# First full raw-Bass version of the two-layer GNN with residual layer norms: a dense pass over all nodes interleaved with three edge passes

A Trainium2 kernel in raw Bass, reviewed for correctness before it was run.

## The reference

~~~python
import numpy as np
import jax
import jax.numpy as jnp
def _softmax(x, axis=-1):
    return jax.nn.softmax(x, axis=axis)
def _gelu(x):
    return jax.nn.gelu(x, approximate=True)
def _silu(x):
    return jax.nn.silu(x)
def _sigmoid(x):
    return jax.nn.sigmoid(x)
def _layernorm(x, axis=-1, eps=1e-05):
    m = jnp.mean(x, axis=axis, keepdims=True)
    v = jnp.var(x, axis=axis, keepdims=True)
    return (x - m) / jnp.sqrt(v + eps)
def _scatter_add(tgt, idx, src, axis=0):
    return tgt.at[idx].add(src)
def _segment_sum(src, seg, n):
    return jax.ops.segment_sum(src, seg, n)
kernel_name = 'mk_gnn_resnorm_d2_gnn_r64_6d0bc6'
def setup_inputs(seed: int=0):
    np.random.seed(seed)
    _w = jnp.asarray
    def _rec_inputs():
        import jax
        import jax.numpy as jnp
        _gk = jax.random.key(seed)
        x = -0.0002928 + 1 * jax.random.normal(jax.random.fold_in(_gk, 1), (100000, 64), jnp.float32)
        src = jax.random.randint(jax.random.fold_in(_gk, 2), (25000,), 0, 100000, jnp.int32)
        dst = jax.random.randint(jax.random.fold_in(_gk, 3), (25000,), 0, 100000, jnp.int32)
        _o = jnp.argsort(dst, stable=True)
        src = src[_o]
        dst = dst[_o]
        edge_attr_32 = 0.000189758 + 1.00013 * jax.random.normal(jax.random.fold_in(_gk, 11), (25000, 32), jnp.float32)
        edge_weight = jax.random.uniform(jax.random.fold_in(_gk, 13), (25000,), jnp.float32, 0.0, 0.999999)
        edge_weight_n2 = jax.random.uniform(jax.random.fold_in(_gk, 14), (25000,), jnp.float32, 0.0, 0.999999)
        return (x, src, dst, edge_attr_32, edge_weight, edge_weight_n2)
    x, src, dst, edge_attr_32, edge_weight, edge_weight_n2 = _rec_inputs()
    def _L0_gnn_setup():
        import jax, jax.numpy as jnp
        import numpy as np
        N, E, D_IN, D_OUT = (1024, 16384, 64, 64)
        EPS = 1e-08
        key = jax.random.key(seed)
        ks = jax.random.split(key, 8)
        h = jax.random.normal(ks[0], (N, D_IN), dtype=jnp.float32)
        edge_index = jax.random.randint(ks[1], (2, E), 0, N, dtype=jnp.int64 if jax.config.jax_enable_x64 else jnp.int32)
        adj_v = jax.random.uniform(ks[2], (E,), dtype=jnp.float32)
        deg_v = jax.random.uniform(ks[3], (E,), dtype=jnp.float32)
        W = jax.random.normal(ks[4], (D_IN, D_OUT), dtype=jnp.float32) / np.sqrt(D_IN)
        b = jax.random.normal(ks[5], (D_OUT,), dtype=jnp.float32) * 0.01
        deg_coeff = jnp.array([0.5, 0.0], dtype=jnp.float32)
        coeff_param = jnp.zeros((3,), dtype=jnp.float32)
        scale_param = 2.0 * jnp.ones((1,), dtype=jnp.float32)
        return {'h': h, 'edge_index': edge_index, 'adj_v': adj_v, 'deg_v': deg_v, 'W': W, 'b': b, 'deg_coeff': deg_coeff, 'coeff_param': coeff_param, 'scale_param': scale_param}
    _L0_gnn_all = _L0_gnn_setup()
    _L0_gnn_in = {k: v for k, v in _L0_gnn_all.items() if k in ('W', 'b', 'deg_coeff', 'coeff_param', 'scale_param')}
    del _L0_gnn_all
    def _L1_gnn_setup():
        import jax, jax.numpy as jnp
        import numpy as np
        N_NODES = 100000
        N_EDGES = 25000
        NODE_DIM = 64
        EDGE_DIM = 32
        HIDDEN = 64
        key = jax.random.key(seed)
        ks = jax.random.split(key, 12)
        def lin(k, out_d, in_d):
            bound = 1.0 / np.sqrt(in_d)
            kw, kb = jax.random.split(k)
            W = jax.random.uniform(kw, (out_d, in_d), jnp.float32, -bound, bound)
            b = jax.random.uniform(kb, (out_d,), jnp.float32, -bound, bound)
            return (W, b)
        x = jax.random.normal(ks[0], (N_NODES, NODE_DIM), jnp.float32)
        edge_index = jax.random.randint(ks[1], (2, N_EDGES), 0, N_NODES, jnp.int64)
        edge_feat = jax.random.normal(ks[2], (N_EDGES, EDGE_DIM), jnp.float32)
        We1, be1 = lin(ks[3], HIDDEN, NODE_DIM * 2 + EDGE_DIM)
        We2, be2 = lin(ks[4], HIDDEN, HIDDEN)
        Wn1, bn1 = lin(ks[5], HIDDEN, NODE_DIM + HIDDEN)
        Wn2, bn2 = lin(ks[6], HIDDEN, HIDDEN)
        return {'x': x, 'edge_index': edge_index, 'edge_feat': edge_feat, 'We1': We1, 'be1': be1, 'We2': We2, 'be2': be2, 'Wn1': Wn1, 'bn1': bn1, 'Wn2': Wn2, 'bn2': bn2}
    _L1_gnn_all = _L1_gnn_setup()
    _L1_gnn_in = {k: v for k, v in _L1_gnn_all.items() if k in ('We1', 'be1', 'We2', 'be2', 'Wn1', 'bn1', 'Wn2', 'bn2')}
    del _L1_gnn_all
    return {'x': x, 'src': src, 'dst': dst, 'edge_attr_32': edge_attr_32, 'edge_weight': edge_weight, 'edge_weight_n2': edge_weight_n2, 'L0_gnn_W': _L0_gnn_in['W'], 'L0_gnn_b': _L0_gnn_in['b'], 'L0_gnn_deg_coeff': _L0_gnn_in['deg_coeff'], 'L0_gnn_coeff_param': _L0_gnn_in['coeff_param'], 'L0_gnn_scale_param': _L0_gnn_in['scale_param'], 'L1_gnn_We1': _L1_gnn_in['We1'], 'L1_gnn_be1': _L1_gnn_in['be1'], 'L1_gnn_We2': _L1_gnn_in['We2'], 'L1_gnn_be2': _L1_gnn_in['be2'], 'L1_gnn_Wn1': _L1_gnn_in['Wn1'], 'L1_gnn_bn1': _L1_gnn_in['bn1'], 'L1_gnn_Wn2': _L1_gnn_in['Wn2'], 'L1_gnn_bn2': _L1_gnn_in['bn2']}
def reference(x, src, dst, edge_attr_32, edge_weight, edge_weight_n2, L0_gnn_W, L0_gnn_b, L0_gnn_deg_coeff, L0_gnn_coeff_param, L0_gnn_scale_param, L1_gnn_We1, L1_gnn_be1, L1_gnn_We2, L1_gnn_be2, L1_gnn_Wn1, L1_gnn_bn1, L1_gnn_Wn2, L1_gnn_bn2):
    import jax
    import jax.numpy as jnp
    def _L0_gnn_ref(h, edge_index, adj_v, deg_v, W, b, deg_coeff, coeff_param, scale_param):
        import jax, jax.numpy as jnp
        import numpy as np
        N, E, D_IN, D_OUT = (1024, 16384, 64, 64)
        EPS = 1e-08
        n_nodes = h.shape[0]
        Wh = h @ W + b
        row, col = (edge_index[0], edge_index[1])
        sc = jax.nn.softplus(deg_coeff[0] * deg_v + deg_coeff[1])
        Wr = Wh[row]
        Wc = Wh[col]
        dot = jnp.sum(Wr * Wc, axis=-1)
        nr = jnp.sqrt(jnp.sum(Wr * Wr, axis=-1))
        nc = jnp.sqrt(jnp.sum(Wc * Wc, axis=-1))
        sim = dot / jnp.maximum(nr * nc, EPS)
        sim_pos = jax.nn.relu(sim)
        sim_neg = -jax.nn.relu(-sim)
        no_diag = (row != col).astype(Wh.dtype)
        base = adj_v * sc * no_diag
        prop_pos = jax.ops.segment_sum((base * sim_pos)[:, None] * Wc, row, num_segments=n_nodes)
        prop_neg = jax.ops.segment_sum((base * sim_neg)[:, None] * Wc, row, num_segments=n_nodes)
        coeff = jax.nn.softmax(coeff_param)
        scale = jax.nn.softplus(scale_param)
        return scale * (coeff[0] * prop_pos + coeff[1] * prop_neg + coeff[2] * Wh)
    def _L1_gnn_ref(x, edge_index, edge_feat, We1, be1, We2, be2, Wn1, bn1, Wn2, bn2):
        import jax, jax.numpy as jnp
        import numpy as np
        N_NODES = 100000
        N_EDGES = 25000
        NODE_DIM = 64
        EDGE_DIM = 32
        HIDDEN = 64
        row, col = (edge_index[0], edge_index[1])
        m_input = jnp.concatenate([x[row], x[col], edge_feat], axis=-1)
        h = jax.nn.silu(m_input @ We1.T + be1)
        m_ij = jax.nn.silu(h @ We2.T + be2)
        agg = jax.ops.segment_sum(m_ij, row, num_segments=x.shape[0])
        h2 = jax.nn.silu(jnp.concatenate([x, agg], axis=-1) @ Wn1.T + bn1)
        return h2 @ Wn2.T + bn2
    edge_index = jnp.stack([src, dst])
    x = _layernorm(x + _L0_gnn_ref(x, edge_index, edge_weight, edge_weight_n2, L0_gnn_W, L0_gnn_b, L0_gnn_deg_coeff, L0_gnn_coeff_param, L0_gnn_scale_param), axis=-1)
    x = _layernorm(x + _L1_gnn_ref(x, edge_index, edge_attr_32, L1_gnn_We1, L1_gnn_be1, L1_gnn_We2, L1_gnn_be2, L1_gnn_Wn1, L1_gnn_bn1, L1_gnn_Wn2, L1_gnn_bn2), axis=-1)
    return x
_drawn_inputs = setup_inputs
def setup_inputs(seed=0):
    import zlib
    import numpy as np
    out = dict(_drawn_inputs(seed))
    spreads = {'L0_gnn_coeff_param': (0.0, 0.1)}
    factors = {'edge_attr_32': 8.0,
     'edge_weight': 5.346,
     'edge_weight_n2': 8.0,
     'L0_gnn_b': 7.852,
     'L0_gnn_deg_coeff': 8.0,
     'L1_gnn_We1': 8.0,
     'L1_gnn_be1': 41.218,
     'L1_gnn_We2': 8.0,
     'L1_gnn_be2': 64.0,
     'L1_gnn_bn1': 3.562}
    for name, (base, spread) in spreads.items():
        noise = np.random.default_rng([zlib.crc32(name.encode()), seed]).standard_normal(out[name].shape)
        drawn = base * np.exp(spread * noise) if base else spread * noise
        out[name] = jnp.asarray(drawn.astype(out[name].dtype))
    for name, factor in factors.items():
        out[name] = (out[name] * factor).astype(out[name].dtype)
    return out
~~~

## The kernel

A first version; none has passed the check yet.

The kernel computes every node densely as if it had no edges, in 98 chunks of 1024 rows. It interleaves this with two edge passes that gather node rows, merge messages of equal source by a matmul against an equality matrix, and scatter-add them into DRAM tables. A third edge pass recomputes the rows that are edge sources and scatters them over the dense output. Centred weights make each layer norm a sum of squares, a Newton reciprocal root and one multiply, and all five engines are ordered by hand-placed semaphores.

~~~python
import concourse.bass as bass
from concourse import mybir
from contextlib import ExitStack
F32 = mybir.dt.float32
I32 = mybir.dt.int32
ALU = mybir.AluOpType
ACT = mybir.ActivationFunctionType
AXX = mybir.AxisListType.X
class Chain:
    def __init__(self, eng, sem, start=0):
        self.eng, self.sem, self.start, self.n = eng, sem, start, 0
    def step(self, ins):
        ins.then_inc(self.sem, 1)
        self.n += 1
        self.eng.wait_ge(self.sem, self.start + self.n)
        self.eng.nop(nofuse=True)
def wait(eng, sem, value):
    eng.wait_ge(sem, value)
    eng.nop(nofuse=True)
def gnn(nc, x, src, dst, edge_attr, edge_w, edge_w2, W, b, deg_coeff, coeff_param, scale_param,
        We1, be1, We2, be2, Wn1, bn1, Wn2, bn2, out):
    N, F = x.shape
    E, EF = edge_attr.shape
    P = 128
    T = -(-E // P)
    G = 4
    GROUPS = T // G
    assert T == GROUPS * G
    FULL = E // T
    REST = E - FULL * T
    assert FULL == P - 1
    TRASH = N
    R = 8
    CH = P * R
    HALF = GROUPS
    B_STEP = -(-(N - CH - HALF * CH) // (HALF - 1))
    B0 = N - CH - (HALF - 1) * B_STEP
    assert B0 <= HALF * CH and B_STEP <= CH
    EPS_LN, EPS_SIM = 1e-5, 1e-8
    S1, S2, S3, S4, S5, S6 = (slice(k * P, (k + 1) * P) for k in range(6))
    sums = nc.dram_tensor("prop_sums", [N + P, F], F32, kind="Internal").ap()
    aggs = nc.dram_tensor("message_sums", [N + P, F], F32, kind="Internal").ap()
    src_rows = nc.dram_tensor("src_rows", [T, P], F32, kind="Internal").ap()
    ctx = ExitStack()
    with ctx:
        def sb(name, shape, dt=F32):
            return ctx.enter_context(nc.sbuf_tensor(name, shape, dt))
        def ps(name):
            return ctx.enter_context(nc.psum_tensor(name, [P, 512], F32))
        def sem(name):
            return ctx.enter_context(nc.semaphore(name))
        ident = sb("ident", [P, P])
        lower = sb("lower", [P, P])
        ones = sb("ones", [1, P])
        lane = sb("lane", [P, 1])
        stage = sb("stage", [P, 9, P])
        wt = sb("wt", [P, 9, P])
        w2x = sb("w2x", [P, F])
        wmean = sb("wmean", [P, 1])
        w2c = sb("w2c", [P, F])
        w2z = sb("w2z", [P, F])
        wh_w = sb("wh_w", [P, P])
        wc_w = sb("wc_w", [P, F])
        z_w = sb("z_w", [P, P])
        n2_w = sb("n2_w", [P, P])
        brow = sb("brow", [P, F])
        brow_c = sb("brow_c", [P, F])
        zrow = sb("zrow", [P, F])
        be2_row = sb("be2_row", [P, F])
        bn2_row = sb("bn2_row", [P, F])
        bn2_c = sb("bn2_c", [P, F])
        zrow8 = sb("zrow8", [1, R, F])
        n2row8 = sb("n2row8", [1, R, F])
        rmean = sb("rmean", [P, 3])
        be1_col = sb("be1_col", [F, 1])
        bn1_col = sb("bn1_col", [P, 1])
        par = sb("par", [P, 6])
        pe_ = sb("par_e", [P, 8])
        cs = sb("cs", [P, 3])
        src_i = sb("src_i", [P, T], I32)
        dst_i = sb("dst_i", [P, T], I32)
        src_f = sb("src_f", [P, T])
        dst_f = sb("dst_f", [P, T])
        base = sb("base", [P, T])
        ew = sb("ew", [P, T])
        ew2 = sb("ew2", [P, T])
        tmp_a = sb("tmp_a", [P, T])
        tmp_b = sb("tmp_b", [P, T])
        gat_idx = sb("gat_idx", [P, T, 2], I32)
        off_trash = sb("off_trash", [P, T])
        sct_idx = sb("sct_idx", [P, T], I32)
        ef = sb("ef", [P, T, EF])
        srct = sb("srct", [P, 2, P])
        y_all = sb("y_all", [P, T, 2 * F])
        gi = sb("gi", [P, G, 2], I32)
        si = sb("si", [P, G], I32)
        xg = sb("xg", [P, G, 2 * F])
        xt = sb("xt", [P, G * P])
        efg = sb("efg", [P, P])
        eft = sb("eft", [P, P])
        ht = sb("ht", [F, G * P])
        srcb = sb("srcb", [P, G, P])
        same = sb("same", [P, G, P])
        before = sb("before", [P, G, P])
        wh = sb("wh", [P, G, 2 * F])
        whc = sb("whc", [P, G, F])
        sq = sb("sq", [P, G, 2 * F])
        prod = sb("prod", [P, G, F])
        n2 = sb("n2", [P, G, 2])
        nn = sb("nn", [P, G])
        dot = sb("dot", [P, G])
        sc1 = sb("sc1", [P, G])
        sc2 = sb("sc2", [P, G])
        cnt = sb("cnt", [P, G])
        msg = sb("msg", [P, G, F])
        sm = sb("sm", [P, G, F])
        rs = sb("rs", [P, 2 * G])
        var = sb("var", [P, 2 * G])
        tmps = sb("tmps", [P, 2 * G])
        vard = sb("vard", [P, R])
        tmpd = sb("tmpd", [P, R])
        xd = sb("xd", [P, R * F])
        xdt = sb("xdt", [P, R * F])
        sqd = sb("sqd", [P, R * F])
        rsd = sb("rsd", [P, R])
        x1d = sb("x1d", [P, R * F])
        hd = sb("hd", [P, R * F])
        vd = sb("vd", [P, R * F])
        od = sb("od", [P, R * F])
        ZW = (N + P) * F // P
        ZC = next(c for c in range(16, 200) if ZW % c == 0)
        zero = sb("zero", [P, ZW // ZC])
        p_t, p_b, p_w, p_z, p_s, p_d, p_e, p_f = (ps(n) for n in
                                                  ("p_t", "p_b", "p_w", "p_z", "p_s", "p_d", "p_e", "p_f"))
        xdt_k = [xdt[:, s] for s in (S1, S2, S3, S4)]
        pads_set = sem("pads_set"); zero_set = sem("zero_set"); consts_set = sem("consts_set")
        edges_in = sem("edges_in"); weights_in = sem("weights_in"); params_in = sem("params_in")
        tables_zero = sem("tables_zero"); ef_in = sem("ef_in")
        wt_ps = sem("wt_ps"); wt_set = sem("wt_set"); weights_set = sem("weights_set")
        srct_ps = sem("srct_ps"); srct_set = sem("srct_set"); src_rows_out = sem("src_rows_out")
        exps = sem("exps"); exp_in = sem("exp_in"); idx_set = sem("idx_set"); src_f_set = sem("src_f_set")
        dve_chain = sem("dve_chain"); pool_chain = sem("pool_chain")
        xd_in = sem("xd_in"); xd_t = sem("xd_t"); xdt_set = sem("xdt_set"); zd_ps = sem("zd_ps")
        sqd_set = sem("sqd_set"); x1d_set = sem("x1d_set"); x1d_t = sem("x1d_t"); x1dt_set = sem("x1dt_set")
        hd_ps = sem("hd_ps"); hd_set = sem("hd_set"); od_ps = sem("od_ps"); vd_set = sem("vd_set")
        sqd2_set = sem("sqd2_set"); od_set = sem("od_set"); od_out = sem("od_out"); dense_chain = sem("dense_chain")
        a_xg = [sem(f"a_xg{j}") for j in range(G)]
        a_srcb = sem("a_srcb"); a_xt_ps = sem("a_xt_ps"); a_xt = sem("a_xt"); a_wh_ps = sem("a_wh_ps")
        a_wh = sem("a_wh"); a_sq = sem("a_sq"); a_y = sem("a_y"); a_msg = sem("a_msg"); a_sum_ps = sem("a_sum_ps")
        a_sum = sem("a_sum"); a_acc = sem("a_acc"); a_same = sem("a_same")
        a_chain = sem("a_chain"); a_idx = sem("a_idx"); a_pool = sem("a_pool")
        b_pg = [sem(f"b_pg{j}") for j in range(G)]
        b_ef = sem("b_ef"); b_srcb = sem("b_srcb"); b_v = sem("b_v"); b_sq = sem("b_sq"); b_x1 = sem("b_x1"); b_xt_ps = sem("b_xt_ps")
        b_xt = sem("b_xt"); b_h_ps = sem("b_h_ps"); b_h = sem("b_h"); b_m_ps = sem("b_m_ps"); b_m0 = sem("b_m0")
        b_m = sem("b_m"); b_same = sem("b_same"); b_sum_ps = sem("b_sum_ps"); b_sum = sem("b_sum"); b_acc = sem("b_acc")
        b_chain = sem("b_chain"); b_pool = sem("b_pool")
        c_ag = [sem(f"c_ag{j}") for j in range(G)]
        c_x1 = sem("c_x1"); c_xt_ps = sem("c_xt_ps"); c_xt = sem("c_xt"); c_h_ps = sem("c_h_ps"); c_h = sem("c_h")
        c_o_ps = sem("c_o_ps"); c_v = sem("c_v"); c_sq = sem("c_sq"); c_out = sem("c_out"); c_sct = sem("c_sct")
        c_chain = sem("c_chain"); c_pool = sem("c_pool")
        def per_edge(a):
            return a[0:FULL * T].rearrange("(p t) -> p t", t=T), a[FULL * T:E].rearrange("(a t) -> a t", a=1)
        def row(a, n=P):
            return a.rearrange("(a f) -> a f", a=1).to_broadcast([n, a.shape[0]])
        N_EDGE = 8
        N_WEIGHT = 22
        block = ctx.enter_context(nc.Block())
        @block.sync
        def _(sp):
            sp.wait_ge(pads_set, 1)
            for a, t in ((src, src_i), (dst, dst_i), (edge_w, ew), (edge_w2, ew2)):
                whole, rest = per_edge(a)
                sp.dma_start(t[0:FULL, :], whole).then_inc(edges_in, 16)
                sp.dma_start(t[FULL:P, 0:REST], rest).then_inc(edges_in, 16)
            sp.dma_start(par[:, 0:3], row(coeff_param)).then_inc(params_in, 16)
            sp.dma_start(par[:, 3:4], row(scale_param)).then_inc(params_in, 16)
            sp.dma_start(par[:, 4:6], row(deg_coeff)).then_inc(params_in, 16)
            loads = [(w2x[0:F, :], W), (w2x[F:P, :], W), (stage[0:F, 0, :], We1[:, 0:P])]
            loads += [(stage[0:F, 1 + j, EF * j:EF * (j + 1)], We1[:, P:P + EF]) for j in range(G)]
            loads += [(stage[0:F, 5, 0:F], We2), (stage[0:F, 6, :], Wn1),
                      (stage[0:F, 7, 0:F], Wn1[:, 0:F]), (stage[F:P, 7, F:P], Wn1[:, 0:F]),
                      (stage[0:F, 8, 0:F], Wn2), (stage[F:P, 8, F:P], Wn2),
                      (brow[:, :], row(b)), (be2_row[:, :], row(be2)), (bn2_row[:, :], row(bn2)),
                      (be1_col[:, :], be1.rearrange("(f a) -> f a", a=1)),
                      (bn1_col[0:F, :], bn1.rearrange("(f a) -> f a", a=1)),
                      (bn1_col[F:P, :], bn1.rearrange("(f a) -> f a", a=1))]
            sp.wait_ge(zero_set, 2)
            for to, of in loads:
                sp.dma_start(to, of).then_inc(weights_in, 16)
            assert len(loads) == N_WEIGHT - 3
            for table in (sums, aggs):
                sp.dma_start(table.rearrange("n f -> (n f)").rearrange("(p c w) -> p c w", p=P, c=ZC),
                             zero[:, :].unsqueeze(1).to_broadcast([P, ZC, ZW // ZC])).then_inc(tables_zero, 16)
            sp.dma_start(ef[0:FULL, :, :], edge_attr[0:FULL * T, :].rearrange("(p t) f -> p t f", t=T)).then_inc(ef_in, 16)
            sp.dma_start(ef[FULL:P, 0:REST, :], edge_attr[FULL * T:E, :].rearrange("(a t) f -> a t f", a=1)).then_inc(ef_in, 16)
            sp.wait_ge(srct_set, 1)
            sp.dma_start(src_rows[0:P, :], srct[:, 0, :]).then_inc(src_rows_out, 16)
            sp.dma_start(src_rows[P:T, :], srct[0:T - P, 1, :]).then_inc(src_rows_out, 16)
            sp.wait_ge(src_rows_out, 32)
            def chunk(a, r0):
                return a[bass.ds(r0, CH), :].rearrange("(p r) f -> p (r f)", r=R)
            def load_srcb(i, sem_in):
                sp.dma_start(srcb[:, :, :].rearrange("p g e -> p (g e)"),
                             src_rows[bass.ds(i * G, G), :].rearrange("(a g) e -> a (g e)", a=1)
                             .to_broadcast([P, G * P])).then_inc(sem_in, 16)
            def store(d, r0):
                wait(sp, od_set, d + 1)
                sp.dma_start(chunk(out, r0), od[:, :]).then_inc(od_out, 16)
            sp.dma_start(xd[:, :], chunk(x, 0)).then_inc(xd_in, 16)
            with sp.Fori(0, HALF) as i:
                wait(sp, a_same, i)
                load_srcb(i, a_srcb)
                wait(sp, xd_t, i + 1)
                sp.dma_start(xd[:, :], chunk(x, (i + 1) * CH)).then_inc(xd_in, 16)
                store(i, i * CH)
                wait(sp, od_out, 16 * (i + 1))
            sp.wait_ge(xd_in, 16 * (HALF + 1))
            sp.dma_start(xd[:, :], chunk(x, B0)).then_inc(xd_in, 16)
            sp.wait_ge(a_same, GROUPS)
            with sp.Fori(0, HALF - 1) as i:
                wait(sp, b_same, i)
                load_srcb(i, b_srcb)
                wait(sp, xd_t, i + HALF + 1)
                sp.dma_start(xd[:, :], chunk(x, (i + 1) * B_STEP + B0)).then_inc(xd_in, 16)
                store(i + HALF, i * B_STEP + B0)
                wait(sp, od_out, 16 * (i + HALF + 1))
            sp.wait_ge(b_same, GROUPS - 1)
            load_srcb(GROUPS - 1, b_srcb)
            store(2 * HALF - 1, (HALF - 1) * B_STEP + B0)
            sp.wait_ge(od_out, 16 * 2 * HALF)
        @block.gpsimd
        def _(pool):
            ch = Chain(pool, pool_chain)
            ch.step(nc.gpsimd.memset(ident[:, :], 0.0))
            ch.step(nc.gpsimd.affine_select(out=ident[:, :], in_=ident[:, :], compare_op=ALU.not_equal, fill=1.0,
                                            base=0, pattern=[[-1, P]], channel_multiplier=1))
            ch.step(nc.gpsimd.memset(lower[:, :], 1.0))
            ch.step(nc.gpsimd.affine_select(out=lower[:, :], in_=lower[:, :], compare_op=ALU.is_gt, fill=0.0,
                                            base=0, pattern=[[-1, P]], channel_multiplier=1))
            ch.step(nc.gpsimd.iota(lane[:, :], pattern=[[0, 1]], base=N, channel_multiplier=1,
                                   allow_small_or_imprecise_dtypes=True))
            nc.gpsimd.memset(ones[:, :], 1.0).then_inc(consts_set, 1)
            def gather(to, table, index, done):
                nc.gpsimd.indirect_dma_start(to, None, table, bass.IndirectOffsetOnAxis(ap=index, axis=0))\
                    .then_inc(done, 16)
            def gathers(i, table, ready, free, done, halves, pool_sem, start):
                ch = Chain(pool, pool_sem, start)
                ch.step(nc.gpsimd.tensor_copy(gi[:, :, :], gat_idx[:, bass.ds(i * G, G), :]))
                wait(pool, free, i)
                for j in range(G):
                    for h in halves:
                        gather(xg[:, j, (h if len(halves) > 1 else 1) * F:(h if len(halves) > 1 else 1) * F + F],
                               table, gi[:, j, h:h + 1], done[j])
            def adds(i, table, ready, acc, pool_sem, start):
                ch = Chain(pool, pool_sem, start)
                wait(pool, acc, 16 * G * i)
                ch.step(nc.gpsimd.tensor_copy(si[:, :], sct_idx[:, bass.ds(i * G, G)]))
                wait(pool, ready, i + 1)
                for j in range(G):
                    wait(pool, acc, 16 * G * i + 16 * j)
                    nc.gpsimd.indirect_dma_start(table, bass.IndirectOffsetOnAxis(ap=si[:, j:j + 1], axis=0),
                                                 sm[:, j, :], None, compute_op=ALU.add).then_inc(acc, 16)
            pool.wait_ge(idx_set, 1)
            gathers(0, x, None, a_xt_ps, a_xg, (0, 1), a_pool, 0)
            pool.wait_ge(tables_zero, 32)
            with pool.Fori(0, GROUPS - 1) as i:
                for j in range(G):
                    wait(pool, a_xg[j], 32 * (i + 1))
                gathers(i + 1, x, None, a_xt_ps, a_xg, (0, 1), a_pool, i * 2 + 1)
                wait(pool, a_idx, i + 1)
                adds(i, sums, a_sum, a_acc, a_pool, i * 2 + 2)
            pool.wait_ge(a_idx, GROUPS)
            adds(GROUPS - 1, sums, a_sum, a_acc, a_pool, 2 * GROUPS - 1)
            pool.wait_ge(a_acc, 16 * T)
            for j in range(G):
                pool.wait_ge(a_xg[j], 32 * GROUPS)
            pool.wait_ge(a_xt_ps, GROUPS)
            gathers(0, sums, None, b_v, b_pg, (0, 1), b_pool, 0)
            with pool.Fori(0, GROUPS - 1) as i:
                for j in range(G):
                    wait(pool, b_pg[j], 32 * (i + 1))
                gathers(i + 1, sums, None, b_v, b_pg, (0, 1), b_pool, i * 2 + 1)
                adds(i, aggs, b_sum, b_acc, b_pool, i * 2 + 2)
            adds(GROUPS - 1, aggs, b_sum, b_acc, b_pool, 2 * GROUPS - 1)
            pool.wait_ge(b_acc, 16 * T)
            for j in range(G):
                pool.wait_ge(b_pg[j], 32 * GROUPS)
            def gathers_c(i, start):
                ch = Chain(pool, c_pool, start)
                ch.step(nc.gpsimd.tensor_copy(gi[:, :, :], gat_idx[:, bass.ds(i * G, G), :]))
                wait(pool, c_v, i)
                for j in range(G):
                    gather(xg[:, j, F:2 * F], aggs, gi[:, j, 0:1], c_ag[j])
            pool.wait_ge(b_v, GROUPS)
            gathers_c(0, 0)
            pool.wait_ge(od_out, 16 * 2 * HALF)
            with pool.Fori(0, GROUPS - 1) as i:
                for j in range(G):
                    wait(pool, c_ag[j], 16 * (i + 1))
                ch = Chain(pool, c_pool, i * 2 + 1)
                ch.step(nc.gpsimd.tensor_copy(gi[:, :, :], gat_idx[:, bass.ds((i + 1) * G, G), :]))
                wait(pool, c_v, i + 1)
                for j in range(G):
                    gather(xg[:, j, F:2 * F], aggs, gi[:, j, 0:1], c_ag[j])
                ch = Chain(pool, c_pool, i * 2 + 2)
                wait(pool, c_sct, 16 * G * i)
                ch.step(nc.gpsimd.tensor_copy(si[:, :], sct_idx[:, bass.ds(i * G, G)]))
                wait(pool, c_out, i + 1)
                for j in range(G):
                    wait(pool, c_sct, 16 * G * i + 16 * j)
                    nc.gpsimd.indirect_dma_start(out, bass.IndirectOffsetOnAxis(ap=si[:, j:j + 1], axis=0),
                                                 sm[:, j, :], None, bounds_check=N - 1, oob_is_err=False)\
                        .then_inc(c_sct, 16)
            scatters_last = GROUPS - 1
            ch = Chain(pool, c_pool, 2 * GROUPS - 1)
            pool.wait_ge(c_sct, 16 * G * (GROUPS - 1))
            ch.step(nc.gpsimd.tensor_copy(si[:, :], sct_idx[:, bass.ds(scatters_last * G, G)]))
            pool.wait_ge(c_out, GROUPS)
            for j in range(G):
                pool.wait_ge(c_sct, 16 * (G * scatters_last + j))
                nc.gpsimd.indirect_dma_start(out, bass.IndirectOffsetOnAxis(ap=si[:, j:j + 1], axis=0),
                                             sm[:, j, :], None, bounds_check=N - 1, oob_is_err=False)\
                    .then_inc(c_sct, 16)
            pool.wait_ge(c_sct, 16 * T)
        @block.tensor
        def _(pe):
            mm, tr = nc.tensor.matmul, nc.tensor.transpose
            pe.wait_ge(consts_set, 1)
            pe.wait_ge(src_f_set, 1)
            tr(p_t[:, 0:P], src_f[:, 0:P], ident[:, :])
            tr(p_t[0:T - P, P:2 * P], src_f[:, P:T], ident[:, :]).then_inc(srct_ps, 1)
            pe.wait_ge(weights_in, 16 * (N_WEIGHT - 3))
            for k in range(9):
                last = tr((p_w, p_z, p_s)[k // 4][:, (k % 4) * P:(k % 4 + 1) * P], stage[:, k, :], ident[:, :])
            last.then_inc(wt_ps, 1)
            pe.wait_ge(weights_set, 2)
            def dense_in(d):
                wait(pe, xd_in, xd_count(d))
                wait(pe, x1dt_set, d)
                for k in range(4):
                    last = tr(p_d[:, k * P:(k + 1) * P], xd[:, k * P:(k + 1) * P], ident[:, :])
                last.then_inc(xd_t, 1)
            def dense_z(d):
                wait(pe, xdt_set, d + 1)
                wait(pe, vd_set, d)
                for k in range(4):
                    mm(p_e[:, k * P:(k + 1) * P], xdt_k[k], z_w[:, :], start=True, stop=False)
                    last = mm(p_e[:, k * P:(k + 1) * P], ones[:, :],
                              zrow8[:, 2 * k:2 * k + 2, :].rearrange("a r f -> a (r f)"), start=False, stop=True)
                last.then_inc(zd_ps, 1)
            def dense_t(d):
                wait(pe, x1d_set, d + 1)
                for k in range(4):
                    last = tr(p_d[:, k * P:(k + 1) * P], x1d[:, k * P:(k + 1) * P], ident[:, :])
                last.then_inc(x1d_t, 1)
            def dense_h(d):
                wait(pe, x1dt_set, d + 1)
                mm(p_f[:, :], wt[:, 7, :], xdt[:, :], start=True, stop=True).then_inc(hd_ps, 1)
            def dense_o(d):
                wait(pe, hd_set, d + 1)
                for k in range(4):
                    mm(p_e[:, k * P:(k + 1) * P], hd[:, k * P:(k + 1) * P], n2_w[:, :], start=True, stop=False)
                    last = mm(p_e[:, k * P:(k + 1) * P], ones[:, :],
                              n2row8[:, 2 * k:2 * k + 2, :].rearrange("a r f -> a (r f)"), start=False, stop=True)
                last.then_inc(od_ps, 1)
            with pe.Fori(0, GROUPS) as i:
                xd_count = lambda d: 16 * d + 16
                dense_in(i)
                wait(pe, a_xt, i)
                for j in range(G):
                    wait(pe, a_xg[j], 32 * (i + 1))
                    last = tr(p_t[:, j * P:(j + 1) * P], xg[:, j, :], ident[:, :])
                last.then_inc(a_xt_ps, 1)
                dense_z(i)
                wait(pe, a_xt, i + 1)
                wait(pe, a_wh, i)
                wait(pe, a_y, i)
                for j in range(G):
                    lhs = xt[:, j * P:(j + 1) * P]
                    mm(p_w[:, j * P:(j + 1) * P], lhs, wh_w[:, :], start=True, stop=True)
                    mm(p_z[:, j * P:(j + 1) * P], lhs, z_w[:, :], start=True, stop=True)
                    last = mm(p_b[:, j * F:(j + 1) * F], lhs, wc_w[:, :], start=True, stop=True)
                last.then_inc(a_wh_ps, 1)
                dense_t(i)
                dense_h(i)
                wait(pe, a_msg, i + 1)
                wait(pe, a_same, i + 1)
                wait(pe, a_sum, i)
                for j in range(G):
                    last = mm(p_s[:, j * F:(j + 1) * F], same[:, j, :], msg[:, j, :], start=True, stop=True)
                last.then_inc(a_sum_ps, 1)
                dense_o(i)
            with pe.Fori(0, GROUPS) as i:
                xd_count = lambda d: 16 * d + 32
                dense_in(i + HALF)
                wait(pe, b_x1, i + 1)
                for j in range(G):
                    tr(p_t[:, j * P:(j + 1) * P], wh[:, j, :], ident[:, :])
                wait(pe, b_m0, i)
                wait(pe, b_ef, i + 1)
                tr(p_z[:, 0:P], efg[:, :], ident[:, :])\
                    .then_inc(b_xt_ps, 1)
                dense_z(i + HALF)
                wait(pe, b_xt, i + 1)
                for j in range(G):
                    s = slice(j * P, (j + 1) * P)
                    mm(p_w[0:F, s], wt[:, 0, 0:F], xt[:, s], start=True, stop=False)
                    last = mm(p_w[0:F, s], wt[:, 1 + j, 0:F], eft[:, :], start=False, stop=True)
                last.then_inc(b_h_ps, 1)
                dense_t(i + HALF)
                wait(pe, b_h, i + 1)
                for j in range(G):
                    last = mm(p_z[:, P + j * F:P + (j + 1) * F], ht[:, j * P:(j + 1) * P], wt[0:F, 5, 0:F],
                              start=True, stop=True)
                last.then_inc(b_m_ps, 1)
                dense_h(i + HALF)
                wait(pe, b_m, i + 1)
                wait(pe, b_same, i + 1)
                for j in range(G):
                    last = mm(p_s[:, j * F:(j + 1) * F], same[:, j, :], msg[:, j, :], start=True, stop=True)
                last.then_inc(b_sum_ps, 1)
                dense_o(i + HALF)
            with pe.Fori(0, GROUPS) as i:
                for j in range(G):
                    wait(pe, c_ag[j], 16 * (i + 1))
                wait(pe, c_x1, i + 1)
                wait(pe, c_xt, i)
                for j in range(G):
                    last = tr(p_t[:, j * P:(j + 1) * P], xg[:, j, :], ident[:, :])
                last.then_inc(c_xt_ps, 1)
                wait(pe, c_xt, i + 1)
                mm(p_w[0:F, :], wt[:, 6, 0:F], xt[:, :], start=True, stop=True).then_inc(c_h_ps, 1)
                wait(pe, c_h, i + 1)
                for j in range(G):
                    last = mm(p_z[:, j * F:(j + 1) * F], ht[:, j * P:(j + 1) * P], n2_w[0:F, 0:F],
                              start=True, stop=True)
                last.then_inc(c_o_ps, 1)
        @block.scalar
        def _(act):
            A = nc.scalar.activation
            act.wait_ge(exp_in, 1)
            A(pe_[:, 0:4], pe_[:, 0:4], ACT.Exp)
            A(tmp_a[:, :], tmp_a[:, :], ACT.Exp).then_inc(exps, 1)
            act.wait_ge(exps, 1)
            A(pe_[:, 3:4], pe_[:, 3:4], ACT.Ln, bias=1.0)
            A(tmp_a[:, :], tmp_a[:, :], ACT.Ln, bias=1.0).then_inc(exps, 1)
            act.wait_ge(srct_ps, 1)
            nc.scalar.copy(srct[:, 0, :], p_t[:, 0:P])
            nc.scalar.copy(srct[0:T - P, 1, :], p_t[0:T - P, P:2 * P]).then_inc(srct_set, 1)
            act.wait_ge(wt_ps, 1)
            nc.scalar.copy(wt[:, 0:4, :].rearrange("p k f -> p (k f)"), p_w[:, :])
            nc.scalar.copy(wt[:, 4:8, :].rearrange("p k f -> p (k f)"), p_z[:, :])
            nc.scalar.copy(wt[:, 8, :], p_s[:, 0:P]).then_inc(wt_set, 1)
            act.wait_ge(wt_set, 1)
            nc.scalar.copy(ht[0:1, 0:1], be1_col[0:1, :]).then_inc(weights_set, 1)
            def dense_xt(d):
                wait(act, xd_t, d + 1)
                wait(act, hd_ps, d)
                nc.scalar.copy(xdt[:, :], p_d[:, :]).then_inc(xdt_set, 1)
            def dense_sq(d):
                wait(act, zd_ps, d + 1)
                wait(act, od_set, d)
                A(sqd[:, :], p_e[:, :], ACT.Square).then_inc(sqd_set, 1)
            def dense_x1t(d):
                wait(act, x1d_t, d + 1)
                nc.scalar.copy(xdt[:, :], p_d[:, :]).then_inc(x1dt_set, 1)
            def dense_silu(d):
                wait(act, hd_ps, d + 1)
                wait(act, od_ps, d)
                A(hd[:, :], p_f[:, :], ACT.Silu, bias=bn1_col[:, :]).then_inc(hd_set, 1)
            def dense_sq2(d):
                wait(act, vd_set, d + 1)
                A(sqd[:, :], vd[:, :], ACT.Square).then_inc(sqd2_set, 1)
            with act.Fori(0, GROUPS) as i:
                dense_xt(i)
                wait(act, a_xt_ps, i + 1)
                wait(act, a_wh_ps, i)
                nc.scalar.copy(xt[:, :], p_t[:, :]).then_inc(a_xt, 1)
                dense_sq(i)
                wait(act, a_wh, i + 1)
                A(sq[:, :, :], wh[:, :, :], ACT.Square).then_inc(a_sq, 1)
                dense_x1t(i)
                dense_silu(i)
                wait(act, a_sum_ps, i + 1)
                wait(act, a_acc, 16 * G * i)
                nc.scalar.copy(sm[:, :, :].rearrange("p g f -> p (g f)"), p_s[:, 0:G * F]).then_inc(a_sum, 1)
                dense_sq2(i)
            act.wait_ge(a_acc, 16 * T)
            with act.Fori(0, GROUPS) as i:
                wait(act, b_xt_ps, i)
                nc.scalar.copy(efg[:, :], ef[:, bass.ds(i * G, G), :].rearrange("p g f -> p (g f)"))\
                    .then_inc(b_ef, 1)
                wait(act, b_v, i + 1)
                A(sq[:, :, :], wh[:, :, :], ACT.Square).then_inc(b_sq, 1)
                dense_xt(i + HALF)
                wait(act, b_xt_ps, i + 1)
                nc.scalar.copy(xt[:, :], p_t[:, :])
                nc.scalar.copy(eft[:, :], p_z[:, 0:P]).then_inc(b_xt, 1)
                nc.scalar.copy(y_all[:, bass.ds(i * G, G), 0:F], wh[:, :, 0:F])
                dense_sq(i + HALF)
                wait(act, b_h_ps, i + 1)
                A(ht[:, :], p_w[0:F, :], ACT.Silu, bias=be1_col[:, :]).then_inc(b_h, 1)
                dense_x1t(i + HALF)
                wait(act, b_m0, i + 1)
                A(msg[:, :, :], prod[:, :, :], ACT.Silu).then_inc(b_m, 1)
                dense_silu(i + HALF)
                wait(act, b_sum_ps, i + 1)
                wait(act, b_acc, 16 * G * i)
                nc.scalar.copy(sm[:, :, :].rearrange("p g f -> p (g f)"), p_s[:, 0:G * F]).then_inc(b_sum, 1)
                dense_sq2(i + HALF)
            with act.Fori(0, GROUPS) as i:
                wait(act, c_v, i)
                nc.scalar.copy(xg[:, :, 0:F], y_all[:, bass.ds(i * G, G), 0:F]).then_inc(c_x1, 1)
                wait(act, c_xt_ps, i + 1)
                nc.scalar.copy(xt[:, :], p_t[:, :]).then_inc(c_xt, 1)
                wait(act, c_h_ps, i + 1)
                A(ht[:, :], p_w[0:F, :], ACT.Silu, bias=bn1_col[0:F, :]).then_inc(c_h, 1)
                wait(act, c_v, i + 1)
                A(sq[:, :, 0:F], wh[:, :, 0:F], ACT.Square).then_inc(c_sq, 1)
        @block.vector
        def _(dve):
            V = nc.vector
            TT, TS, STT = V.tensor_tensor, V.tensor_scalar, V.scalar_tensor_tensor
            V.memset(src_i[96:P, :], N + P - 1)
            V.memset(dst_i[96:P, :], 0)
            V.memset(ew[96:P, :], 0.0)
            V.memset(ew2[96:P, :], 0.0).then_inc(pads_set, 1)
            V.memset(ef[96:P, :, :], 0.0).then_inc(zero_set, 1)
            V.memset(zero[:, :], 0.0)
            V.memset(stage[:, :, :], 0.0).then_inc(zero_set, 1)
            ch = Chain(dve, dve_chain)
            ch.step(V.memset(wh_w[:, :], 0.0))
            ch.step(V.memset(z_w[:, :], 0.0))
            ch.step(V.memset(wc_w[:, :], 0.0))
            ch.step(V.memset(n2_w[:, :], 0.0))
            dve.wait_ge(consts_set, 1)
            dve.wait_ge(edges_in, 16 * N_EDGE)
            V.tensor_copy(src_f[:, :], src_i[:, :]).then_inc(src_f_set, 1)
            dve.wait_ge(src_f_set, 1)
            ch.step(V.tensor_copy(dst_f[:, :], dst_i[:, :]))
            TS(gat_idx[:, :, 0], src_f[:, :], float(N - 1), None, ALU.min)
            TS(gat_idx[:, :, 1], dst_f[:, :], float(N - 1), None, ALU.min).then_inc(idx_set, 1)
            ch.step(TS(off_trash[:, :], src_f[:, :], lane[:, :], None, ALU.subtract))
            dve.wait_ge(params_in, 48)
            ch.step(TS(ew2[:, :], ew2[:, :], par[:, 4:5], par[:, 5:6], ALU.mult, ALU.add))
            ch.step(TS(tmp_b[:, :], ew2[:, :], -1.0, None, ALU.mult))
            ch.step(TT(tmp_a[:, :], ew2[:, :], tmp_b[:, :], ALU.min))
            ch.step(V.tensor_reduce(pe_[:, 4:5], par[:, 0:3], AXX, ALU.max))
            ch.step(TS(pe_[:, 0:3], par[:, 0:3], pe_[:, 4:5], None, ALU.subtract))
            ch.step(TS(pe_[:, 5:6], par[:, 3:4], -1.0, None, ALU.mult))
            TT(pe_[:, 3:4], pe_[:, 5:6], par[:, 3:4], ALU.min).then_inc(exp_in, 1)
            dve.wait_ge(exps, 2)
            ch.step(STT(tmp_b[:, :], ew2[:, :], 0.0, tmp_a[:, :], ALU.max, ALU.add))
            ch.step(TT(base[:, :], tmp_b[:, :], ew[:, :], ALU.mult))
            ch.step(TT(tmp_b[:, :], src_f[:, :], dst_f[:, :], ALU.not_equal))
            ch.step(TT(base[:, :], base[:, :], tmp_b[:, :], ALU.mult))
            ch.step(STT(pe_[:, 6:7], par[:, 3:4], 0.0, pe_[:, 3:4], ALU.max, ALU.add))
            ch.step(V.tensor_reduce(pe_[:, 5:6], pe_[:, 0:3], AXX, ALU.add))
            ch.step(V.reciprocal(pe_[:, 7:8], pe_[:, 5:6]))
            ch.step(TS(cs[:, :], pe_[:, 0:3], pe_[:, 7:8], pe_[:, 6:7], ALU.mult, ALU.mult))
            dve.wait_ge(weights_in, 16 * (N_WEIGHT - 3))
            def centre(to, of, mean):
                ch.step(V.tensor_reduce(mean, of, AXX, ALU.add))
                ch.step(TS(mean, mean, 1.0 / F, None, ALU.mult))
                ch.step(TS(to, of, mean, None, ALU.subtract))
            centre(w2c[:, :], w2x[:, :], wmean[:, :])
            centre(brow_c[:, :], brow[:, :], rmean[:, 0:1])
            centre(bn2_c[:, :], bn2_row[:, :], rmean[:, 1:2])
            ch.step(TS(zrow[:, :], brow_c[:, :], cs[:, 2:3], None, ALU.mult))
            for r in range(R):
                V.tensor_copy(zrow8[:, r, :], zrow[0:1, :])
                ch.step(V.tensor_copy(n2row8[:, r, :], bn2_c[0:1, :]))
            ch.step(TT(w2z[:, :], ident[:, 0:F], ident[:, F:P], ALU.add))
            ch.step(TS(w2z[:, :], w2z[:, :], -1.0 / F, None, ALU.add))
            ch.step(STT(w2z[:, :], w2c[:, :], cs[:, 2:3], w2z[:, :], ALU.mult, ALU.add))
            for lo, hi in ((0, F), (F, P)):
                V.tensor_copy(wh_w[lo:hi, lo:hi], w2x[lo:hi, :])
                ch.step(V.tensor_copy(z_w[lo:hi, lo:hi], w2z[lo:hi, :]))
            ch.step(V.tensor_copy(wc_w[F:P, :], w2c[F:P, :]))
            dve.wait_ge(wt_set, 1)
            for lo, hi in ((0, F), (F, P)):
                centre(n2_w[lo:hi, lo:hi], wt[lo:hi, 8, lo:hi], rmean[lo:hi, 2:3])
            V.tensor_copy(rmean[:, 2:3], rmean[:, 1:2]).then_inc(weights_set, 1)
            dve.wait_ge(weights_set, 2)
            dve.wait_ge(ef_in, 32)
            def r8(a):
                return a[:, :].rearrange("p (r f) -> p r f", f=F)
            DENSE_STEPS = 4
            def rsqrt(ch, y, v, w):
                wi = w.bitcast(I32)
                ch.step(TS(wi, v.bitcast(I32), 1, None, ALU.logical_shift_right))
                ch.step(TS(y.bitcast(I32), wi, -1.0, float(0x5F3759DF), ALU.mult, ALU.add))
                for _ in range(3):
                    ch.step(TT(w, y, y, ALU.mult))
                    ch.step(STT(w, w, -0.5, v, ALU.mult, ALU.mult))
                    ch.step(STT(y, w, 1.5, y, ALU.add, ALU.mult))
            def rstd(ch, y, v, w):
                ch.step(TS(v, v, 1.0 / F, EPS_LN, ALU.mult, ALU.add))
                rsqrt(ch, y, v, w)
            def dense_ln1(ch, d):
                wait(dve, sqd_set, d + 1)
                ch.step(V.tensor_reduce(vard[:, :], r8(sqd), AXX, ALU.add))
                rstd(ch, rsd[:, :], vard[:, :], tmpd[:, :])
                TT(r8(x1d), r8(p_e), rsd[:, :].unsqueeze(2).to_broadcast([P, R, F]), ALU.mult).then_inc(x1d_set, 1)
            def dense_v(d):
                wait(dve, od_ps, d + 1)
                wait(dve, x1d_set, d + 1)
                TT(vd[:, :], p_e[:, :], x1d[:, :], ALU.add).then_inc(vd_set, 1)
            def dense_ln2(ch, d):
                wait(dve, sqd2_set, d + 1)
                ch.step(V.tensor_reduce(vard[:, :], r8(sqd), AXX, ALU.add))
                rstd(ch, rsd[:, :], vard[:, :], tmpd[:, :])
                wait(dve, od_out, 16 * d)
                TT(r8(od), r8(vd), rsd[:, :].unsqueeze(2).to_broadcast([P, R, F]), ALU.mult).then_inc(od_set, 1)
            def same_src(i, srcb_in, count, done):
                wait(dve, srcb_in, count)
                TT(same[:, :, :], srcb[:, :, :],
                   src_f[:, bass.ds(i * G, G)].unsqueeze(2).to_broadcast([P, G, P]), ALU.is_equal).then_inc(done, 1)
            def bc(a, n):
                return a.unsqueeze(2).to_broadcast([P, a.shape[1], n])
            A_STEPS = 52
            with dve.Fori(0, GROUPS) as i:
                ch = Chain(dve, a_chain, i * A_STEPS)
                grp = bass.ds(i * G, G)
                wait(dve, a_sum_ps, i)
                same_src(i, a_srcb, 16 * (i + 1), a_same)
                wait(dve, a_same, i + 1)
                ch.step(TT(before[:, :, :], same[:, :, :],
                           lower[:, :].unsqueeze(1).to_broadcast([P, G, P]), ALU.mult))
                ch.step(V.tensor_reduce(cnt[:, :], before[:, :, :], AXX, ALU.add))
                ch.step(TS(cnt[:, :], cnt[:, :], 0.0, None, ALU.is_equal))
                ch.step(TT(cnt[:, :], cnt[:, :], off_trash[:, grp], ALU.mult))
                TS(sct_idx[:, grp], cnt[:, :], lane[:, :], None, ALU.add).then_inc(a_idx, 1)
                dense_ln1(ch, i)
                wait(dve, a_wh_ps, i + 1)
                wait(dve, a_sq, i)
                ch.step(TT(whc[:, :, :], p_b[:, 0:G * F].rearrange("p (g f) -> p g f", f=F),
                           brow_c[:, :].unsqueeze(1).to_broadcast([P, G, F]), ALU.add))
                TT(wh[:, :, :].rearrange("p g (h f) -> p (g h) f", f=F), r8(p_w),
                   brow[:, :].unsqueeze(1).to_broadcast([P, R, F]), ALU.add).then_inc(a_wh, 1)
                TT(y_all[:, grp, :].rearrange("p g (h f) -> p (g h) f", f=F), r8(p_z),
                   zrow[:, :].unsqueeze(1).to_broadcast([P, R, F]), ALU.add).then_inc(a_y, 1)
                wait(dve, a_wh, i + 1)
                ch.step(TT(prod[:, :, :], wh[:, :, 0:F], wh[:, :, F:2 * F], ALU.mult))
                ch.step(V.tensor_reduce(dot[:, :], prod[:, :, :], AXX, ALU.add))
                wait(dve, a_sq, i + 1)
                ch.step(V.tensor_reduce(n2[:, :, :].rearrange("p g h -> p (g h)"),
                                        sq[:, :, :].rearrange("p g (h f) -> p (g h) f", f=F), AXX, ALU.add))
                ch.step(TT(nn[:, :], n2[:, :, 0], n2[:, :, 1], ALU.mult))
                ch.step(TS(nn[:, :], nn[:, :], EPS_SIM ** 2, None, ALU.max))
                rsqrt(ch, rs[:, 0:G], nn[:, :], tmps[:, 0:G])
                ch.step(TT(dot[:, :], dot[:, :], rs[:, 0:G], ALU.mult))
                ch.step(TS(sc1[:, :], dot[:, :], 0.0, cs[:, 0:1], ALU.max, ALU.mult))
                ch.step(TS(sc2[:, :], dot[:, :], 0.0, cs[:, 1:2], ALU.min, ALU.mult))
                ch.step(TT(sc1[:, :], sc1[:, :], sc2[:, :], ALU.add))
                ch.step(TT(sc1[:, :], sc1[:, :], base[:, grp], ALU.mult))
                TT(msg[:, :, :], whc[:, :, :], bc(sc1[:, :], F), ALU.mult).then_inc(a_msg, 1)
                dense_v(i)
                dense_ln2(ch, i)
                assert ch.n == A_STEPS, ch.n
            dve.wait_ge(a_y, GROUPS)
            dve.wait_ge(a_sum_ps, GROUPS)
            B_STEPS = 39
            with dve.Fori(0, GROUPS) as i:
                ch = Chain(dve, b_chain, i * B_STEPS)
                grp = bass.ds(i * G, G)
                for j in range(G):
                    wait(dve, b_pg[j], 32 * (i + 1))
                wait(dve, b_xt_ps, i)
                wait(dve, b_h, i)
                TT(wh[:, :, :], y_all[:, grp, :], xg[:, :, :], ALU.add).then_inc(b_v, 1)
                wait(dve, b_sq, i + 1)
                ch.step(V.tensor_reduce(var[:, :], sq[:, :, :].rearrange("p g (h f) -> p (g h) f", f=F), AXX, ALU.add))
                rstd(ch, rs[:, :], var[:, :], tmps[:, :])
                TT(wh[:, :, :].rearrange("p g (h f) -> p (g h) f", f=F),
                   wh[:, :, :].rearrange("p g (h f) -> p (g h) f", f=F), bc(rs[:, :], F), ALU.mult).then_inc(b_x1, 1)
                wait(dve, b_sum_ps, i)
                same_src(i, b_srcb, 16 * (i + 1), b_same)
                dense_ln1(ch, i + HALF)
                wait(dve, b_m_ps, i + 1)
                wait(dve, b_m, i)
                TT(prod[:, :, :], p_z[:, P:P + G * F].rearrange("p (g f) -> p g f", f=F),
                   be2_row[:, :].unsqueeze(1).to_broadcast([P, G, F]), ALU.add).then_inc(b_m0, 1)
                dense_v(i + HALF)
                dense_ln2(ch, i + HALF)
                assert ch.n == B_STEPS, ch.n
            C_STEPS = 14
            with dve.Fori(0, GROUPS) as i:
                ch = Chain(dve, c_chain, i * C_STEPS)
                wait(dve, c_o_ps, i + 1)
                ch.step(TT(prod[:, :, :], p_z[:, 0:G * F].rearrange("p (g f) -> p g f", f=F),
                           bn2_c[:, :].unsqueeze(1).to_broadcast([P, G, F]), ALU.add))
                TT(wh[:, :, 0:F], prod[:, :, :], xg[:, :, 0:F], ALU.add).then_inc(c_v, 1)
                wait(dve, c_sq, i + 1)
                ch.step(V.tensor_reduce(var[:, 0:G], sq[:, :, 0:F], AXX, ALU.add))
                rstd(ch, rs[:, 0:G], var[:, 0:G], tmps[:, 0:G])
                wait(dve, c_sct, 16 * G * i)
                TT(sm[:, :, :], wh[:, :, 0:F], bc(rs[:, 0:G], F), ALU.mult).then_inc(c_out, 1)
                assert ch.n == C_STEPS, ch.n
_INS = ['x', 'src', 'dst', 'edge_attr_32', 'edge_weight', 'edge_weight_n2', 'L0_gnn_W', 'L0_gnn_b',
        'L0_gnn_deg_coeff', 'L0_gnn_coeff_param', 'L0_gnn_scale_param', 'L1_gnn_We1', 'L1_gnn_be1', 'L1_gnn_We2',
        'L1_gnn_be2', 'L1_gnn_Wn1', 'L1_gnn_bn1', 'L1_gnn_Wn2', 'L1_gnn_bn2']
_OUTS = [((100000, 64), 'float32')]
def kernel(**inputs):
    import numpy as _np
    import concourse.bacc as _bacc
    from concourse import mybir as _mybir
    from concourse.bass_utils import run_bass_kernel_spmd as _run
    nc = _bacc.Bacc("TRN2", target_bir_lowering=False, num_devices=1)
    arrays, args = {}, []
    for name in _INS:
        a = _np.ascontiguousarray(inputs[name])
        arrays[f"in_{name}_dram"] = a
        args.append(nc.dram_tensor(f"in_{name}_dram", a.shape, _mybir.dt.from_np(a.dtype), kind="ExternalInput").ap())
    for i, (shape, dtype) in enumerate(_OUTS):
        dt = _mybir.dt.from_np(_np.dtype(dtype))
        args.append(nc.dram_tensor(f"out_{i}_dram", shape, dt, kind="ExternalOutput").ap())
    gnn(nc, *args)
    r = _run(nc, [arrays], core_ids=[0])
    return r.results[0]["out_0_dram"]
~~~

## The check

The check is the build for the chip, then a run in the instruction-level simulator with its race detector on. The run must end, and the outputs must be finite and agree with the reference within bounds. The ways it can end:

A. it passes
B. a data race: two accesses to the same memory (SBUF, PSUM or DRAM) that nothing orders, a PSUM bank conflict among them
C. a semaphore race: a wait that different increments can meet, or an increment or clear that is not ordered with a wait and can change what the wait sees
D. deadlock or hang: instructions wait on each other for ever, whether the build finds the cycle, the simulator stops, or the run times out
E. NaN or inf turns up in an output or on the way
F. wrong values: finite, but they differ from the reference by more than the check allows
G. a read of memory that was never written or still holds another tile's data, or an access out of bounds
H. the build refuses the kernel: no space, an operand or instruction that the hardware rules do not allow, or a check of the builder such as low-precision accumulation
I. the chip stops the program with an error

## The review, before the run

**Sizes.** T=196, GROUPS=HALF=49, FULL=127 and REST=108. B_STEP=1017 and B0=50160. Phase A covers rows 0 to 50175, and the last B chunk is 98976 to 99999. Overlapping rows get equal values, and `wait(sp, od_out, ...)` serialises the stores.

**Chain counts.** `rsqrt` is 11 steps and `rstd` 12.
- A: 4+13+1+3+2+11+5+13=52. B: 13+13+13=39. C: 14. All match the asserts.
- Pool: 49 gather copies plus 48 add copies give 97, the start `2 * GROUPS - 1`.

**DMA counts.**
- `loads` has 19 entries, matching `N_WEIGHT - 3`.
- `xd_in` reaches 16·50 after A, then 16·51 with the B0 chunk. The PE's `16 * d + 32` at d=49 is 816, the same number. The unused 50th chunk is overwritten only after its own wait.
- `a_xg[j]`, `b_pg[j]` and `c_ag[j]` are waited at full totals. The next gather needs `a_xt_ps`, `b_v` or `c_v`, so no later increment can satisfy an earlier wait.
- `weights_set` has two producers, but both waiters ask for 2.

**PSUM banks.** All eight are used.
- `p_e`: `dense_z` waits `vd_set`; `dense_o` follows `x1d_set` and `hd_set`. ACT's square precedes DVE's read through `sqd_set`.
- `p_d`: guarded by `x1dt_set` and `xdt_set`. `p_f`: guarded by `hd_set`.
- `p_z` in B: the transpose waits `b_m0`, and the message matmul waits `b_h`, which ACT issues after the `eft` copy.
- `p_s` in B has no `b_sum` wait. `wait(pe, b_m, i + 1)` covers it, because ACT issues that SiLU after the previous trip's `sm` copy.
- `start=True` on column slices is safe: each group closes before the next opens in that bank.

**SBUF reuse.**
- `wh` in B: `wait(dve, b_h, i)` covers ACT's `y_all` copy, `b_xt_ps` the PE transposes, and `b_sq` the square.
- `msg` in B: ACT waited `b_sum_ps` in the previous trip.
- `same`: `a_sum_ps`/`b_sum_ps`, with explicit totals between phases.
- `sm`: `a_acc`, `b_acc`, `c_sct`. In C trip 0, DVE reaches it through `c_o_ps`, `c_ag` and Pool's `b_acc` wait.
- `gi` and `si` are rewritten only after the DMAs using them finish.
- `xdt` holds x and then x1; `x1d_t` follows `dense_z` on PE, and the next trip waits `hd_ps`.
- Same-engine reads after writes have a chain step, a self-wait such as `a_wh` or `a_same`, or another engine's reply.

**DRAM.** Adds wait for each earlier add. Indices within one scatter are unique, because non-first lanes go to row N+p. The C scatter waits for every dense store and drops indices above N-1.

**Deadlock.** Walking A, B and C trip by trip, each engine's first blocked wait is fed by work already issued. `a_sum` needs only the previous trip's adds, and `od_set` only the previous store. SP handles the last `srcb` load outside the B loop.

**Uninitialised reads.** `stage` is fully cleared; `ef` and the edge arrays are padded on partitions 96 to 127 before their loads. Pad source 100127 equals lane 127, so it lands in trash, and the gather index is clamped. Only the written 68 rows of `srct[:, 1, :]` are stored.

**Numerics.** Node ids are below 2^24, so float equality is exact. The seed constant rounds by 33 integer units, and three Newton steps remove that. `EPS_SIM ** 2` under the root matches the reference maximum. Softplus uses the stable form. Centring is sound because x1 has zero mean.

**Least trust.** Resources come first. SBUF adds up to about 204.6 thousand bytes per partition, near 200 KiB. The Trainium skill's SBUF page gives roughly 208 KiB usable, so it fits with about 8 KiB spare. Some 93 semaphores are used, under the 256 on the core, of which some are reserved. Many register-valued waits sit in one loop body, and the builder's handling of them cannot be settled by reading. The second doubt is the frequent reliance on in-order completion within an engine, such as the `zero` memset covered by the later `stage` increment.

Chances: A 0.63, B 0.08, C 0.02, D 0.04, E 0.01, F 0.08, G 0.02, H 0.11, I 0.01.

Forecast: A

## The result

The version passed the check.

## Why

The pass confirms that this version builds, ends, raises no race and agrees with the reference. No earlier try and no run with a part left out is shown. The reasons below come from the code, and every "would have" is not run.

**Scatter-add.** The accumulating DMA reads its destination and writes it later, so two adds to one row must not overlap.
- Inside one column, `before` leaves only the first lane of equal sources on the real row. Every other lane p goes to row N+p, so the indices are unique.
- Across columns, `wait(pool, acc, 16 * G * i + 16 * j)` makes each add wait for all earlier ones. With 25000 random sources over 100000 nodes, about 3100 equal pairs are expected, and the row N+p can be hit by any column. Without the `16 * j` term, two adds of one group could lose a sum.

**Tables read in the next pass.** Pass B gathers `sums` only after `pool.wait_ge(a_acc, 16 * T)`. Pass C gathers `aggs` only after `pool.wait_ge(b_acc, 16 * T)`. The corrected rows are written only after `pool.wait_ge(od_out, 16 * 2 * HALF)`. Without that last wait, a dense store could land over a corrected row.

**PSUM.** In B the bank `p_s` has no wait of its own on `b_sum`.
- `wait(pe, b_m, i + 1)` covers it, because ACT issues that SiLU after the previous trip's copy out of `p_s`. PE's earlier waits of the same trip on `b_xt` and `b_h` cover it as well, because ACT issues those instructions after the same copy.
- `p_z` holds both the edge-feature transpose and the message product. `b_h` follows the `eft` copy on ACT, and `wait(pe, b_m0, i)` holds the next transpose until DVE has read the product.
- Accumulating pairs close one column slice before the next opens. The Trainium skill's PSUM page says that a first matmul clears the written-bits of its whole bank on the quadrants it writes. On the chip, issuing all four `start=True` matmuls first would therefore have lost sums silently.

**Waits inherited through other engines.** ACT reads `ef` in B without waiting on `ef_in`. DVE waits on it before its A loop, and ACT waits in A on DVE's later `a_wh`; `a_idx`, Pool and `act.wait_ge(a_acc, 16 * T)` give a second path. The bias columns reach ACT the same way: PE waits on `weights_in`, then signals `wt_ps`.

**Counts.** The chains give 52, 39 and 14 steps, and the asserts check them when the kernel is built. `xd_in` reaches 16·51 = 816 when the B0 chunk has landed, which is `16 * d + 32` at d=49. If `xd_count` had kept `16 * d + 16` in B, PE could have transposed the discarded fiftieth chunk in place of B0.

**Same-engine order.** Dependent DVE steps wait on the chain semaphore. The exceptions wait on a named semaphore, such as `a_same`, or on another engine's reply. Unsignalled writes, such as `zero` and the first half of `gat_idx`, are covered by a later increment of the same in-order engine.

**Numerics.** Centred weights and biases make each norm input zero-mean, so a sum of squares divided by F is the variance. The integer seed is slightly rounded in fp32, and three Newton steps absorb that.

The evidence does not settle the numerical margin, which guards are redundant, or the speed.

## On a chip

Not run on a chip: `exp`, `ln` and SiLU come from ScalarE's activation tables, which the Trainium skill's ScalarE page describes as piecewise fits with an error budget per function, so the margin there is unknown. Nothing shown tells how the chip drops out-of-range rows under `bounds_check=N - 1, oob_is_err=False`, on which the last pass depends.

## The review in hindsight

The forecast was right. What decided it was following each buffer to an ordering that is not written beside it. The clearest step is "`wait(pe, b_m, i + 1)` covers it, because ACT issues that SiLU after the previous trip's `sm` copy", which closes a bank that looks unguarded. The chain counts and the 816 for `xd_in` closed two other likely slips with numbers.

One gap is real. The review asks only whether `ef` is padded, not who orders its load against ACT, which never waits on `ef_in`. The order exists, through DVE and `a_wh`, but it was not traced. The bias columns that ACT reads were also left out.

The place given least trust was resources. The shapes add up to 204,404 bytes per partition, close to the review's figure, and all 93 semaphores fit. The further doubt about register-valued waits rested on no rule in the text, and the build accepted them.

## What to carry to other kernels

Where a buffer has no wait of its own, look for the order through a later increment of the same engine or through a third engine before calling it a race, and name the waits and in-order neighbours that carry it; two DMAs of one queue are not such neighbours when the second reads or overwrites what the first writes. In code that adds to DRAM rows by DMA, check uniqueness inside one transfer and a completion wait between transfers separately. When two loops share a running semaphore count, work out its value at the seam, transfers issued between the loops included.
